# A change to a kernel

A Trainium2 kernel in raw Bass. Each change is traced through the code before it is run; then its result is given, and at the end why.

## The inputs

The reference program's inputs, by name, type and shape:

~~~text
x: float32 [16, 128, 256]
ctx_1024: float32 [16, 128, 256]
g_xattn: float32 [1]
g_ffn: float32 [1]
L0_ffn_router_w: float32 [256, 8]
L0_ffn_w1: float32 [8, 256, 1024]
L0_ffn_b1: float32 [8, 1024]
L0_ffn_w2: float32 [8, 1024, 256]
L0_ffn_b2: float32 [8, 256]
~~~

## The kernel

This version passes the check below.

~~~python
import math
from contextlib import ExitStack
import numpy as np
import concourse.bass as bass
from concourse import mybir
ALU = mybir.AluOpType
ACT = mybir.ActivationFunctionType
AX = mybir.AxisListType
F32 = mybir.dt.float32
BF16 = mybir.dt.bfloat16
I32 = mybir.dt.int32
U32 = mybir.dt.uint32
P = 128
B, S, D = 16, 128, 256
HEADS, HD = 16, 16
E, H, TOPK = 8, 1024, 2
TOKENS = B * S
DC = D // P
HC = H // P
TILES = TOKENS * TOPK // P + E - 1
TCOLS = TILES + 1
EPS = 1e-5
HOT = 4
SPARE = P
CQ, SQ, CK, SK = 0, D, 2 * D, 3 * D
IDENT = 4 * D
CAUSAL = IDENT + P
IOTA = CAUSAL + P
TOKEN1 = IOTA + P
SPARE1 = TOKEN1 + B
BELOW8 = SPARE1 + 1
NCONST = BELOW8 + E
IDENT_B, BEFORE_B, ONES_B, NCONST_B = 0, P, 2 * P, 3 * P
def constants():
    half = HD // 2
    base = (np.arange(0, HD, 2, dtype=np.float32) + np.float32(0.4 * HD)) / np.float32(1.4 * HD)
    pos = np.arange(S, dtype=np.float64)
    scale = base.astype(np.float64)[None, :] ** (pos / 512.0)[:, None]
    freq = (1.0 / 10000.0 ** (np.arange(half, dtype=np.float32) / np.float32(half))).astype(np.float32)
    angle = (pos[:, None].astype(np.float32) * freq[None, :]).astype(np.float64)
    gamma = (1.0 - np.exp(np.linspace(math.log(1 / 32), math.log(1 / 512), HEADS))).astype(np.float32)
    decay = gamma.astype(np.float64)[None, :] ** pos[:, None]
    c = np.zeros((P, NCONST), np.float32)
    for at_cos, at_sin, factor in ((CQ, SQ, decay[:, :, None] * scale[:, None, :]),
                                   (CK, SK, 1 / (decay[:, :, None] * scale[:, None, :]))):
        cos = np.cos(angle)[:, None, :] * factor
        sin = np.sin(angle)[:, None, :] * factor
        c[:, at_cos:at_cos + D] = np.stack([cos, cos], -1).reshape(S, D)
        c[:, at_sin:at_sin + D] = np.stack([-sin, sin], -1).reshape(S, D)
    c[:, IDENT:IDENT + P] = np.eye(P)
    c[:, CAUSAL:CAUSAL + P] = np.triu(np.ones((P, P)))
    c[:, IOTA:IOTA + P] = np.arange(P)
    c[:, TOKEN1:TOKEN1 + B] = 1 + np.arange(P)[:, None] + P * np.arange(B)
    c[:, SPARE1] = 1 + TOKENS + np.arange(P)
    c[:, BELOW8:BELOW8 + E] = np.arange(E) - E
    cb = np.zeros((P, NCONST_B), np.float32)
    cb[:, IDENT_B:IDENT_B + P] = np.eye(P)
    cb[:, BEFORE_B:BEFORE_B + P] = np.triu(np.ones((P, P)), 1)
    cb[:, ONES_B:ONES_B + P] = 1
    return c, cb
def swapped(ap):
    return ap.rearrange("p (a b) -> p a b", b=2)[:, :, ::-1]
def pairs(ap):
    return ap.rearrange("p (a b) -> p a b", b=2)
def build(nc, x, ctx, gates, router_w, w1, b1, w2, b2, const, const_b, out):
    with ExitStack() as stack:
        def sb(name, shape, dt):
            return stack.enter_context(nc.sbuf_tensor(name, shape, dt))
        def psum(name, shape, dt=F32):
            return stack.enter_context(nc.psum_tensor(name, shape, dt))
        def sem(name):
            return stack.enter_context(nc.semaphore(name))
        def sem2(name):
            return [sem(f"{name}{par}") for par in range(2)]
        x_rows = x.rearrange("b s d -> (b s) d")
        ctx_rows = ctx.rearrange("b s d -> (b s) d")
        w1_rows = w1.rearrange("e d h -> (e d) h")
        w2_rows = w2.rearrange("e h d -> (e h) d")
        normed_dram = nc.dram_tensor("normed_rows", [TOKENS, 2 * D], BF16, kind="Internal").ap()
        cst = sb("cst", [P, NCONST], F32)
        cstb = sb("cstb", [P, NCONST_B], BF16)
        gate = sb("gate", [P, 2], F32)
        minus_half = sb("minus_half", [P, 1], F32)
        rw = sb("rw", [P, DC, E], F32)
        b1c = sb("b1c", [P, E * HC], F32)
        zero_rows = sb("zero_rows", [P, D], F32)
        w1s = sb("w1s", [P, E * 2 * DC * H], BF16)
        w2s = sb("w2s", [P, E * 2 * HC * D], BF16)
        raw = sb("raw", [P, 4 * H], F32)
        raw1 = [raw[:, par * H:(par + 1) * H] for par in range(2)]
        raw2 = [raw[:, (2 + par) * H:(3 + par) * H] for par in range(2)]
        b2bc = raw[:, 0:E * D]
        act32 = raw[:, E * D:E * D + H]
        xin = [sb(f"xin{p}", [P, D], F32) for p in range(2)]
        cin = [sb(f"cin{p}", [P, D], F32) for p in range(2)]
        stats = sb("stats", [P, 6], F32)
        mean1 = sb("mean1", [P, 2], F32)
        veps1 = sb("veps1", [P, 1], F32)
        rstd1 = sb("rstd1", [P, 1], F32)
        xn = sb("xn", [P, D], F32)
        turn = sb("turn", [P, D], F32)
        kturn = sb("kturn", [P, D], F32)
        qrot = sb("qrot", [P, D], F32)
        krot = sb("krot", [P, D], F32)
        ksplit = sb("ksplit", [P, HEADS, 2, HD], BF16)
        qhi = sb("qhi", [P, HEADS, 2, HD], BF16)
        qlo = sb("qlo", [P, HEADS, 2, HD], BF16)
        kqT = sb("kqT", [P, 3, 4, P], BF16)
        smask = [sb(f"smask{j}", [P, 4, P], F32) for j in range(4)]
        halves = smask[0][:, :, :].rearrange("p g n -> p (g n)")[:, 0:NCONST_B]
        x1 = [sb(f"x1_{p}", [P, D], F32) for p in range(2)]
        stats2 = sb("stats2", [P, 6], F32)
        mean2 = sb("mean2", [P, 2], F32)
        veps2 = sb("veps2", [P, 1], F32)
        rstd2 = sb("rstd2", [P, 1], F32)
        x2n = sb("x2n", [P, D], F32)
        x2split = [sb(f"x2split{p}", [P, 2 * D], BF16) for p in range(2)]
        x2T = sb("x2T", [P, DC, P], F32)
        logits = sb("logits", [P, B * E], F32)
        others = sb("others", [P, B * E], F32)
        ties = sb("ties", [P, B * E], F32)
        first = sb("first", [P, B], F32)
        best = sb("best", [P, TOPK, B], F32)
        onehot = sb("onehot", [P, TOPK, B, E], F32)
        chosen = sb("chosen", [P, B + 1, E], BF16)
        count_i = sb("count_i", [P, E], I32)
        tiles_i = sb("tiles_i", [P, E], I32)
        tiles_f = sb("tiles_f", [P, E], F32)
        ends = sb("ends", [P, E], F32)
        starts = sb("starts", [P, E], F32)
        slot = sb("slot", [P, B, E], F32)
        slot_k = sb("slot_k", [P, TOPK, B, E], F32)
        slots = sb("slots", [P, TOPK * B], F32)
        slots_i = sb("slots_i", [P, TOPK * B], I32)
        tile_i = sb("tile_i", [P, TOPK * B], I32)
        tile_f = sb("tile_f", [P, TOPK * B], F32)
        lane_f = sb("lane_f", [P, TOPK * B], F32)
        gap = sb("gap", [P, B], F32)
        ratio = sb("ratio", [P, B], F32)
        total = sb("total", [P, B], F32)
        inverse = sb("inverse", [P, B], F32)
        weight = sb("weight", [P, TOPK * B], F32)
        lane_hot = [sb(f"lane_hot{n}", [P, P], F32) for n in range(HOT)]
        tile_hot = [sb(f"tile_hot{n}", [P, 2, TCOLS], F32) for n in range(HOT)]
        table = sb("table", [P, 2, TCOLS], F32)
        slot_gate = table[:, 1, :]
        row_less1 = sb("row_less1", [P, TCOLS], F32)
        empty = sb("empty", [P, TCOLS], F32)
        gather_row = sb("gather_row", [P, TCOLS], I32)
        scatter_row = sb("scatter_row", [P, TCOLS], I32)
        gather_now = [sb(f"gather_now{p}", [P, 1], I32) for p in range(2)]
        scatter_now = [sb(f"scatter_now{p}", [P, 1], I32) for p in range(2)]
        tile_ge = sb("tile_ge", [1, TCOLS, E], F32)
        tile_exp = sb("tile_exp", [1, TCOLS], F32)
        tile_expert = sb("tile_expert", [1, TCOLS], I32)
        rows_in = [sb(f"rows_in{p}", [P, 2 * D], BF16) for p in range(2)]
        rowsT = [sb(f"rowsT{p}", [P, 2, DC, P], BF16) for p in range(2)]
        ghi = [sb(f"ghi{p}", [P, HC, P], BF16) for p in range(2)]
        glo = [sb(f"glo{p}", [P, HC, P], BF16) for p in range(2)]
        ysum = sb("ysum", [P, D], F32)
        yout = [sb(f"yout{p}", [P, D], F32) for p in range(2)]
        bank = [psum(f"bank{n}", [P, 512]) for n in range(8)]
        sc_ps = bank[0:4]
        kq_ps = bank[4].bitcast(BF16) if hasattr(bank[4], "bitcast") else bank[4][:, :].bitcast(BF16)
        kq_ps = bank[4][:, :].bitcast(BF16)
        ql_ps = bank[5][:, :].bitcast(BF16)
        o_ps = bank[6]
        r_ps = bank[7]
        rank_ps = bank[0]
        table_ps = bank[1]
        h_ps = [[bank[0], bank[1]], [bank[2], bank[3]]]
        t_ps = bank[4][:, :].bitcast(BF16)
        y_ps = [bank[5], bank[6]]
        const_in, gates_in, b2_in = sem("const_in"), sem("gates_in"), sem("b2_in")
        zeros_set, zeros_out = sem("zeros_set"), sem("zeros_out")
        half_set, gates_ready, halves_ok = sem("half_set"), sem("gates_ready"), sem("halves_ok")
        halves_in = sem("halves_in")
        xc_in, raw_in = sem2("xc_in"), sem2("raw_in")
        stats1_ok, mean1_ok, veps1_ok, rstd1_ok = sem("stats1_ok"), sem("mean1_ok"), sem("veps1_ok"), sem("rstd1_ok")
        kterms, krot_ok, khi_ok, k_ok = sem("kterms"), sem("krot_ok"), sem("khi_ok"), sem("k_ok")
        xn_ok, qterms, qrot_ok, qhi_ok, q_ok = sem("xn_ok"), sem("qterms"), sem("qrot_ok"), sem("qhi_ok"), sem("q_ok")
        kqT_made, kqT_ok, qlT_ok = sem("kqT_made"), sem("kqT_ok"), sem("qlT_ok")
        score_made = sem("score_made")
        s0_ok, copied, selected = sem("s0_ok"), sem("copied"), sem("selected")
        pv_made, x1_ok = sem("pv_made"), sem("x1_ok")
        x1_out, x2_out = sem2("x1_out"), sem2("x2_out")
        stats2_ok, mean2_ok, veps2_ok, rstd2_ok = sem("stats2_ok"), sem("mean2_ok"), sem("veps2_ok"), sem("rstd2_ok")
        x2n_ok, x2hi_ok, x2lo_ok = sem("x2n_ok"), sem("x2hi_ok"), sem("x2lo_ok")
        x2T_made, x2T_ok, logit_made, logit_ok = sem("x2T_made"), sem("x2T_ok"), sem("logit_made"), sem("logit_ok")
        w1hi_ok, w1lo_ok, w2hi_ok, w2lo_ok = sem("w1hi_ok"), sem("w1lo_ok"), sem("w2hi_ok"), sem("w2lo_ok")
        route_step, chosen_ok, rank_made = sem("route_step"), sem("chosen_ok"), sem("rank_made")
        gap_ok, ratio_ok = sem("gap_ok"), sem("ratio_ok")
        hot_ok, hot_used = sem("hot_ok"), sem("hot_used")
        experts_ok, slots_ok = sem("experts_ok"), sem("slots_ok")
        gathered, scattered = sem2("gathered"), sem2("scattered")
        gather_set, scatter_set = sem("gather_set"), sem("scatter_set")
        rowsT_made, rowsT_ok = sem("rowsT_made"), sem("rowsT_ok")
        h_made, gelu_ok, ghi_ok, glo_ok = sem("h_made"), sem("gelu_ok"), sem("ghi_ok"), sem("glo_ok")
        y_made, ysum_ok, yout_ok = sem("y_made"), sem("ysum_ok"), sem("yout_ok")
        block = stack.enter_context(nc.Block())
        def over_sequences(eng, step):
            step(0, 0, 0)
            step(1, 0, 1)
            with eng.Fori(1, B // 2 - 1) as i:
                step(2 * i, i, 0)
                step(2 * i + 1, i, 1)
            step(B - 2, B // 2 - 1, 0)
            step(B - 1, B // 2 - 1, 1)
        def following(t, k, par):
            return t + 1, (k + 1 if par else k), 1 - par
        def w1_at(t, k, par):
            return k * (2 * DC * H) + par * H
        def w2_at(t, k, par):
            return k * (2 * HC * D) + par * H
        def own(eng, sem, value):
            if not isinstance(value, int):
                value = eng.lower_val(value)
            eng.wait_ge(const_in, 48)
            eng.wait_ge(sem, value)
        def is_first(t):
            return isinstance(t, int) and t == 0
        def is_last(t):
            return isinstance(t, int) and t == B - 1
        def over_tiles(eng, step):
            step(0, 0, 0)
            step(1, 0, 1)
            with eng.Fori(1, TILES // 2 - 1) as i:
                step(2 * i, i, 0)
                step(2 * i + 1, i, 1)
            for t in range(TILES - 3, TILES):
                step(t, t // 2, t % 2)
        @block.sync
        def _(sp):
            def load_seq(t, k, par):
                sp.dma_start(xin[par][:, :], x_rows[bass.ds(t * P, P), :]).then_inc(xc_in[par], 16)
                sp.dma_start(cin[par][:, :], ctx_rows[bass.ds(t * P, P), :]).then_inc(xc_in[par], 16)
            def load_raw(t, k, par):
                sp.dma_start(raw1[par], w1_rows[bass.ds(t * P, P), :]).then_inc(raw_in[par], 16)
                sp.dma_start(raw2[par].rearrange("p (c d) -> p c d", c=4),
                             w2_rows[bass.ds(t * 4 * P, 4 * P), :].rearrange("(c p) d -> p c d", p=P)
                             ).then_inc(raw_in[par], 16)
            load_seq(0, 0, 0)
            sp.dma_start(cst[:, :], const).then_inc(const_in, 16)
            sp.dma_start(halves[:, :], const_b).then_inc(halves_in, 16)
            sp.dma_start(gate[:, :], gates.to_broadcast([P, 2])).then_inc(gates_in, 16)
            sp.dma_start(rw[:, :, :], router_w.rearrange("(c p) e -> p c e", p=P)).then_inc(const_in, 16)
            sp.dma_start(b1c[:, :], b1).then_inc(const_in, 16)
            load_seq(1, 0, 1)
            load_raw(0, 0, 0)
            load_raw(1, 0, 1)
            sp.wait_ge(zeros_set, 1)
            sp.dma_start(out[TOKENS:TOKENS + SPARE, :], zero_rows[:, :]).then_inc(zeros_out, 16)
            def step(t, k, par):
                sp.wait_ge(x1_ok, t + 1)
                sp.dma_start(out[bass.ds(t * P, P), :], x1[par][:, :]).then_inc(x1_out[par], 16)
                if not (isinstance(t, int) and t >= B - 2):
                    load_seq(t + 2, k + 1, par)
                    sp.wait_ge(w1lo_ok, t + 1)
                    sp.wait_ge(w2lo_ok, t + 1)
                    load_raw(t + 2, k + 1, par)
                sp.wait_ge(x2lo_ok, t + 1)
                sp.dma_start(normed_dram[bass.ds(t * P, P), :], x2split[par][:, :]).then_inc(x2_out[par], 16)
            over_sequences(sp, step)
            sp.wait_ge(w1lo_ok, B)
            sp.wait_ge(w2lo_ok, B)
            sp.dma_start(b2bc, b2.to_broadcast([P, E * D])).then_inc(b2_in, 16)
            sp.wait_ge(scattered[0], 16 * (TILES // 2 + 1))
            sp.wait_ge(scattered[1], 16 * (TILES // 2))
        @block.gpsimd
        def _(pool):
            pool.memset(zero_rows[:, :], 0.0).then_inc(zeros_set, 1)
            pool.memset(minus_half[:, :], -0.5).then_inc(half_set, 1)
            pool.wait_ge(half_set, 1)
            def inverse_root(t, mean, mean_ok, veps, veps_ok, rstd, rstd_ok):
                own(pool, mean_ok, t + 1)
                pool.tensor_scalar(veps[:, :], mean[:, 1:2], EPS, None, ALU.add).then_inc(veps_ok, 1)
                pool.wait_ge(veps_ok, t + 1)
                pool.tensor_tensor(rstd[:, :], veps[:, :], minus_half[:, :], ALU.pow).then_inc(rstd_ok, 1)
            inverse_root(0, mean1, mean1_ok, veps1, veps1_ok, rstd1, rstd1_ok)
            def step(t, k, par):
                if not is_last(t):
                    inverse_root(t + 1, mean1, mean1_ok, veps1, veps1_ok, rstd1, rstd1_ok)
                for j in range(1, 4):
                    own(pool, copied, 3 * t + j)
                    pool.affine_select(out=smask[j][:, :, :], in_=smask[j][:, :, :], compare_op=ALU.is_ge,
                                       fill=0.0, base=0, pattern=[[0, 4], [1, P]],
                                       channel_multiplier=-1).then_inc(selected, 1)
                pool.wait_ge(w2hi_ok, t + 1)
                at = w2_at(t, k, par)
                pool.tensor_tensor(w2s[:, bass.ds(at + HC * D, H)], raw2[par], w2s[:, bass.ds(at, H)],
                                   ALU.subtract).then_inc(w2lo_ok, 1)
                inverse_root(t, mean2, mean2_ok, veps2, veps2_ok, rstd2, rstd2_ok)
            over_sequences(pool, step)
            def gather(t, k, par):
                pool.tensor_copy(gather_now[par][:, :], gather_row[:, bass.ds(t, 1)]).then_inc(gather_set, 1)
                own(pool, gather_set, t + 1)
                pool.indirect_dma_start(
                    out=rows_in[par][:, :], out_offset=None, in_=normed_dram,
                    in_offset=bass.IndirectOffsetOnAxis(ap=gather_now[par][:, :], axis=0),
                    bounds_check=TOKENS - 1).then_inc(gathered[par], 16)
            pool.wait_ge(slots_ok, 2)
            for par in range(2):
                pool.wait_ge(x2_out[par], 16 * (B // 2))
                pool.wait_ge(x1_out[par], 16 * (B // 2))
            pool.wait_ge(zeros_out, 16)
            gather(0, 0, 0)
            gather(1, 0, 1)
            def tile(t, k, par):
                if not (isinstance(t, int) and t >= TILES - 2):
                    pool.wait_ge(rowsT_made, t + 1)
                    gather(t + 2, k + 1, par)
                pool.tensor_copy(scatter_now[par][:, :], scatter_row[:, bass.ds(t, 1)]).then_inc(scatter_set, 1)
                pool.wait_ge(scatter_set, t + 1)
                pool.wait_ge(yout_ok, t + 1)
                own(pool, scattered[1 - par], 16 * (k + par))
                pool.indirect_dma_start(
                    out=out, out_offset=bass.IndirectOffsetOnAxis(ap=scatter_now[par][:, :], axis=0),
                    in_=yout[par][:, :], in_offset=None, bounds_check=TOKENS + SPARE - 1,
                    compute_op=ALU.add).then_inc(scattered[par], 16)
            over_tiles(pool, tile)
        @block.scalar
        def _(act):
            act.wait_ge(gates_in, 16)
            nc.scalar.activation(gate[:, :], gate[:, :], ACT.Tanh).then_inc(gates_ready, 1)
            act.wait_ge(halves_in, 16)
            nc.scalar.copy(cstb[:, :], halves[:, :]).then_inc(halves_ok, 1)
            def heads(ap):
                return ap.rearrange("p (h d) -> p h d", d=HD)
            def split_kq(t, k, par):
                act.wait_ge(kqT_made, 2 * t)
                act.wait_ge(krot_ok, t + 1)
                nc.scalar.copy(ksplit[:, :, 0, :], heads(krot[:, :])).then_inc(khi_ok, 1)
                act.wait_ge(qrot_ok, t + 1)
                nc.scalar.copy(qhi[:, :, :, :],
                               heads(qrot[:, :]).unsqueeze(2).to_broadcast([P, HEADS, 2, HD])).then_inc(qhi_ok, 1)
            def evacuate(t, k, par):
                act.wait_ge(kqT_made, 2 * (t + 1))
                nc.scalar.copy(kqT[:, 2, :, :], ql_ps[:, 0:4 * P]).then_inc(qlT_ok, 1)
            split_kq(0, 0, 0)
            evacuate(0, 0, 0)
            def step(t, k, par):
                for j in range(1, 4):
                    act.wait_ge(score_made, 4 * t + j + 1)
                    if not is_first(t):
                        act.wait_ge(pv_made, 4 * t + j - 3)
                    nc.scalar.copy(smask[j][:, :, :], sc_ps[j][:, :]).then_inc(copied, 1)
                if not is_first(t):
                    transposed_norm(t - 1)
                if not is_last(t):
                    split_kq(*following(t, k, par))
                act.wait_ge(raw_in[par], 32 * (k + 1))
                nc.scalar.copy(w2s[:, bass.ds(w2_at(t, k, par), H)], raw2[par]).then_inc(w2hi_ok, 1)
                nc.scalar.copy(w1s[:, bass.ds(w1_at(t, k, par), H)], raw1[par]).then_inc(w1hi_ok, 1)
                if not is_last(t):
                    evacuate(*following(t, k, par))
                act.wait_ge(x2n_ok, t + 1)
                act.wait_ge(x2_out[par], 16 * k)
                nc.scalar.copy(x2split[par][:, 0:D], x2n[:, :]).then_inc(x2hi_ok, 1)
            def transposed_norm(t):
                act.wait_ge(x2T_made, t + 1)
                nc.scalar.copy(x2T[:, :, :], r_ps[:, 0:D]).then_inc(x2T_ok, 1)
            over_sequences(act, step)
            transposed_norm(B - 1)
            act.wait_ge(gap_ok, 1)
            nc.scalar.activation(ratio[:, :], gap[:, :], ACT.Exp).then_inc(ratio_ok, 1)
            act.wait_ge(experts_ok, 1)
            act.wait_ge(w1lo_ok, B)
            act.wait_ge(w2lo_ok, B)
            def tile(t, k, par):
                e = act.value_load(tile_expert[0:1, bass.ds(t, 1)], min_val=0, max_val=E - 1)
                for half in range(2):
                    act.wait_ge(h_made, 2 * t + half + 1)
                    act.wait_ge(glo_ok, 2 * t + half - 1 if half else 2 * t)
                    for c in range(4 * half, 4 * half + 4):
                        last = nc.scalar.activation(act32[:, c * P:(c + 1) * P],
                                                    h_ps[par][half][:, c % 4 * P:(c % 4 + 1) * P],
                                                    ACT.Gelu, bias=b1c[:, bass.ds(e * HC + c, 1)])
                    last.then_inc(gelu_ok, 1)
            over_tiles(act, tile)
        @block.vector
        def _(dve):
            dve.wait_ge(const_in, 48)
            dve.wait_ge(gates_ready, 1)
            def statistics(t, data, stat, stat_ok, mean, mean_ok):
                nc.vector.bn_stats(stat[:, :], data).then_inc(stat_ok, 1)
                own(dve, stat_ok, t + 1)
                nc.vector.bn_aggr(mean[:, :], stat[:, :]).then_inc(mean_ok, 1)
            def heads(ap):
                return ap.rearrange("p (h d) -> p h d", d=HD)
            def prepare_k(t, k, par):
                dve.wait_ge(xc_in[par], 32 * (k + 1))
                statistics(t, xin[par][:, :], stats, stats1_ok, mean1, mean1_ok)
                dve.wait_ge(khi_ok, t)
                nc.vector.tensor_tensor(krot[:, :], cin[par][:, :], cst[:, CK:CK + D], ALU.mult).then_inc(kterms, 1)
                nc.vector.tensor_tensor(pairs(kturn[:, :]), swapped(cin[par][:, :]), pairs(cst[:, SK:SK + D]),
                                        ALU.mult).then_inc(kterms, 1)
                dve.wait_ge(kterms, 2 * (t + 1))
                nc.vector.tensor_tensor(krot[:, :], krot[:, :], kturn[:, :], ALU.add).then_inc(krot_ok, 1)
            def prepare_q(t, k, par):
                dve.wait_ge(rstd1_ok, t + 1)
                nc.vector.tensor_scalar(xn[:, :], xin[par][:, :], mean1[:, 0:1], rstd1[:, 0:1],
                                        ALU.subtract, ALU.mult).then_inc(xn_ok, 1)
                dve.wait_ge(xn_ok, t + 1)
                nc.vector.tensor_tensor(qrot[:, :], xn[:, :], cst[:, CQ:CQ + D], ALU.mult).then_inc(qterms, 1)
                nc.vector.tensor_tensor(pairs(turn[:, :]), swapped(xn[:, :]), pairs(cst[:, SQ:SQ + D]),
                                        ALU.mult).then_inc(qterms, 1)
                dve.wait_ge(qterms, 2 * (t + 1))
                nc.vector.tensor_tensor(qrot[:, :], qrot[:, :], turn[:, :], ALU.add).then_inc(qrot_ok, 1)
                dve.wait_ge(khi_ok, t + 1)
                nc.vector.tensor_tensor(ksplit[:, :, 1, :], heads(krot[:, :]), ksplit[:, :, 0, :],
                                        ALU.subtract).then_inc(k_ok, 1)
                dve.wait_ge(qhi_ok, t + 1)
                nc.vector.tensor_tensor(qlo[:, :, :, :],
                                        heads(qrot[:, :]).unsqueeze(2).to_broadcast([P, HEADS, 2, HD]),
                                        qhi[:, :, :, :], ALU.subtract).then_inc(q_ok, 1)
            def evacuate(t, k, par):
                dve.wait_ge(kqT_made, 2 * t + 1)
                nc.vector.tensor_copy(kqT[:, 0:2, :, :], kq_ps[:, 0:8 * P]).then_inc(kqT_ok, 1)
            def keep_logits(t):
                dve.wait_ge(logit_made, t + 1)
                nc.vector.tensor_copy(logits[:, bass.ds(t * E, E)], r_ps[:, D:D + E]).then_inc(logit_ok, 1)
            prepare_k(0, 0, 0)
            prepare_q(0, 0, 0)
            evacuate(0, 0, 0)
            def step(t, k, par):
                if not is_last(t):
                    prepare_k(*following(t, k, par))
                dve.wait_ge(score_made, 4 * t + 1)
                nc.vector.tensor_tensor(smask[0][:, :, :], sc_ps[0][:, :].rearrange("p (g n) -> p g n", g=4),
                                        cst[:, CAUSAL:CAUSAL + P].unsqueeze(1).to_broadcast([P, 4, P]),
                                        ALU.mult).then_inc(s0_ok, 1)
                if not is_last(t):
                    prepare_q(*following(t, k, par))
                    evacuate(*following(t, k, par))
                if not is_first(t):
                    keep_logits(t - 1)
                dve.wait_ge(pv_made, 4 * (t + 1))
                dve.wait_ge(x1_out[par], 16 * k)
                nc.vector.scalar_tensor_tensor(out=x1[par][:, :], in0=o_ps[:, 0:D], scalar=gate[:, 0:1],
                                               in1=xin[par][:, :], op0=ALU.mult, op1=ALU.add).then_inc(x1_ok, 1)
                dve.wait_ge(x1_ok, t + 1)
                statistics(t, x1[par][:, :], stats2, stats2_ok, mean2, mean2_ok)
                dve.wait_ge(w1hi_ok, t + 1)
                at = w1_at(t, k, par)
                nc.vector.tensor_tensor(w1s[:, bass.ds(at + DC * H, H)], raw1[par], w1s[:, bass.ds(at, H)],
                                        ALU.subtract).then_inc(w1lo_ok, 1)
                dve.wait_ge(rstd2_ok, t + 1)
                dve.wait_ge(x2T_made, t)
                nc.vector.tensor_scalar(x2n[:, :], x1[par][:, :], mean2[:, 0:1], rstd2[:, 0:1],
                                        ALU.subtract, ALU.mult).then_inc(x2n_ok, 1)
                dve.wait_ge(x2hi_ok, t + 1)
                nc.vector.tensor_tensor(x2split[par][:, D:2 * D], x2n[:, :], x2split[par][:, 0:D],
                                        ALU.subtract).then_inc(x2lo_ok, 1)
            over_sequences(dve, step)
            keep_logits(B - 1)
            steps = 0
            def then(ins):
                nonlocal steps
                steps += 1
                ins.then_inc(route_step, 1)
                dve.wait_ge(route_step, steps)
            def by_sequence(ap):
                return ap.rearrange("p (b e) -> p b e", e=E)
            def over_experts(ap):
                return ap.unsqueeze(2).to_broadcast([P, B, E])
            below8 = cst[:, BELOW8:BELOW8 + E].unsqueeze(1).to_broadcast([P, B, E])
            dve.wait_ge(logit_ok, B)
            for choice in range(TOPK):
                left = logits if choice == 0 else others
                then(nc.vector.tensor_reduce(best[:, choice, :], by_sequence(left[:, :]), AX.X, ALU.max))
                then(nc.vector.tensor_tensor(by_sequence(ties[:, :]), by_sequence(left[:, :]),
                                             over_experts(best[:, choice, :]), ALU.is_equal))
                then(nc.vector.tensor_tensor(by_sequence(ties[:, :]), by_sequence(ties[:, :]), below8, ALU.mult))
                then(nc.vector.tensor_reduce(first[:, :], by_sequence(ties[:, :]), AX.X, ALU.min))
                then(nc.vector.tensor_tensor(onehot[:, choice, :, :], below8, over_experts(first[:, :]),
                                             ALU.is_equal))
                if choice == 0:
                    then(nc.vector.scalar_tensor_tensor(
                        out=others[:, :], in0=onehot[:, 0, :, :].rearrange("p b e -> p (b e)"), scalar=-3e38,
                        in1=logits[:, :], op0=ALU.mult, op1=ALU.add))
            nc.vector.tensor_tensor(gap[:, :], best[:, 1, :], best[:, 0, :], ALU.subtract).then_inc(gap_ok, 1)
            nc.vector.memset(chosen[:, B, :], 0.0).then_inc(chosen_ok, 1)
            nc.vector.tensor_tensor(chosen[:, 0:B, :], onehot[:, 0, :, :], onehot[:, 1, :, :],
                                    ALU.add).then_inc(chosen_ok, 1)
            dve.wait_ge(ratio_ok, 1)
            then(nc.vector.tensor_scalar(total[:, :], ratio[:, :], 1.0, None, ALU.add))
            then(nc.vector.reciprocal(inverse[:, :], total[:, :]))
            then(nc.vector.tensor_scalar(weight[:, 0:B], inverse[:, :], gate[:, 1:2], None, ALU.mult))
            then(nc.vector.tensor_tensor(weight[:, B:2 * B], weight[:, 0:B], ratio[:, :], ALU.mult))
            dve.wait_ge(rank_made, 1)
            then(nc.vector.tensor_scalar(count_i[:, :], rank_ps[:, B * E:(B + 1) * E], float(P - 1), None, ALU.add))
            then(nc.vector.tensor_scalar(tiles_i[:, :], count_i[:, :], 7, None, ALU.arith_shift_right))
            then(nc.vector.tensor_copy(tiles_f[:, :], tiles_i[:, :]))
            then(nc.vector.tensor_tensor_scan(ends[:, :], tiles_f[:, :], tiles_f[:, :], 0.0, ALU.add, ALU.bypass))
            then(nc.vector.tensor_tensor(starts[:, :], ends[:, :], tiles_f[:, :], ALU.subtract))
            then(nc.vector.tensor_tensor(
                tile_ge[:, :, :], cst[0:1, IOTA:IOTA + TCOLS].unsqueeze(2).to_broadcast([1, TCOLS, E]),
                ends[0:1, :].unsqueeze(1).to_broadcast([1, TCOLS, E]), ALU.is_ge))
            then(nc.vector.tensor_reduce(tile_exp[:, :], tile_ge[:, :, :], AX.X, ALU.add))
            nc.vector.tensor_scalar(tile_expert[:, :], tile_exp[:, :], float(E - 1), None,
                                    ALU.min).then_inc(experts_ok, 1)
            then(nc.vector.tensor_scalar(starts[:, :], starts[:, :], float(P), None, ALU.mult))
            then(nc.vector.tensor_tensor(slot[:, :, :], rank_ps[:, 0:B * E].rearrange("p (b e) -> p b e", e=E),
                                         starts[:, :].unsqueeze(1).to_broadcast([P, B, E]), ALU.add))
            for choice in range(TOPK):
                then(nc.vector.tensor_tensor(slot_k[:, choice, :, :], onehot[:, choice, :, :], slot[:, :, :],
                                             ALU.mult))
            then(nc.vector.tensor_reduce(slots[:, :], slot_k[:, :, :, :].rearrange("p k b e -> p (k b) e"),
                                         AX.X, ALU.add))
            then(nc.vector.tensor_copy(slots_i[:, :], slots[:, :]))
            then(nc.vector.tensor_scalar(tile_i[:, :], slots_i[:, :], 7, None, ALU.arith_shift_right))
            then(nc.vector.tensor_copy(tile_f[:, :], tile_i[:, :]))
            then(nc.vector.scalar_tensor_tensor(out=lane_f[:, :], in0=tile_f[:, :], scalar=-float(P),
                                                in1=slots[:, :], op0=ALU.mult, op1=ALU.add))
            def hot(pair, seq, n):
                nc.vector.tensor_scalar(lane_hot[n][:, :], cst[:, IOTA:IOTA + P], lane_f[:, bass.ds(pair, 1)],
                                        None, ALU.is_equal).then_inc(hot_ok, 1)
                nc.vector.tensor_scalar(tile_hot[n][:, 0, :], cst[:, IOTA:IOTA + TCOLS],
                                        tile_f[:, bass.ds(pair, 1)], cst[:, bass.ds(TOKEN1 + seq, 1)],
                                        ALU.is_equal, ALU.mult).then_inc(hot_ok, 1)
                nc.vector.tensor_scalar(tile_hot[n][:, 1, :], cst[:, IOTA:IOTA + TCOLS],
                                        tile_f[:, bass.ds(pair, 1)], weight[:, bass.ds(pair, 1)],
                                        ALU.is_equal, ALU.mult).then_inc(hot_ok, 1)
            for n in range(HOT):
                hot(n, n, n)
            for choice in range(TOPK):
                with dve.Fori(0 if choice else 1, B // HOT) as i:
                    for n in range(HOT):
                        dve.wait_ge(hot_used, (choice * (B // HOT) + i - 1) * HOT + n + 1)
                        hot(choice * B + i * HOT + n, i * HOT + n, n)
            dve.wait_ge(hot_used, TOPK * B)
            then(nc.vector.tensor_copy(table[:, :, :], table_ps[:, 0:2 * TCOLS]))
            then(nc.vector.tensor_scalar(row_less1[:, :], table[:, 0, :], -1.0, None, ALU.add))
            then(nc.vector.tensor_scalar(empty[:, :], table[:, 0, :], 0.0, cst[:, SPARE1:SPARE1 + 1],
                                         ALU.is_equal, ALU.mult))
            nc.vector.tensor_scalar(gather_row[:, :], row_less1[:, :], 0.0, None, ALU.max).then_inc(slots_ok, 1)
            nc.vector.tensor_tensor(scatter_row[:, :], row_less1[:, :], empty[:, :], ALU.add).then_inc(slots_ok, 1)
            def rows_transposed(t, k, par):
                dve.wait_ge(rowsT_made, t + 1)
                nc.vector.tensor_copy(rowsT[par][:, :, :, :], t_ps[:, 0:4 * P]).then_inc(rowsT_ok, 1)
            dve.wait_ge(b2_in, 16)
            dve.wait_ge(experts_ok, 1)
            rows_transposed(0, 0, 0)
            rows_transposed(1, 0, 1)
            def tile(t, k, par):
                e = dve.value_load(tile_expert[0:1, bass.ds(t, 1)], min_val=0, max_val=E - 1)
                for half in range(2):
                    c = slice(4 * half, 4 * half + 4)
                    piece = act32[:, 4 * half * P:4 * (half + 1) * P].rearrange("p (c n) -> p c n", c=4)
                    dve.wait_ge(gelu_ok, 2 * t + half + 1)
                    nc.vector.tensor_copy(ghi[par][:, c, :], piece).then_inc(ghi_ok, 1)
                    dve.wait_ge(ghi_ok, 2 * t + half + 1)
                    nc.vector.tensor_tensor(glo[par][:, c, :], piece, ghi[par][:, c, :],
                                            ALU.subtract).then_inc(glo_ok, 1)
                if not (isinstance(t, int) and t >= TILES - 2):
                    rows_transposed(t + 2, k + 1, par)
                dve.wait_ge(y_made, t + 1)
                nc.vector.tensor_tensor(ysum[:, :], y_ps[par][:, 0:D], b2bc[:, bass.ds(e * D, D)],
                                        ALU.add).then_inc(ysum_ok, 1)
                dve.wait_ge(ysum_ok, t + 1)
                dve.wait_ge(scattered[par], 16 * k)
                nc.vector.tensor_scalar(yout[par][:, :], ysum[:, :], slot_gate[:, bass.ds(t, 1)], None,
                                        ALU.mult).then_inc(yout_ok, 1)
            over_tiles(dve, tile)
        @block.tensor
        def _(pe):
            pe.wait_ge(const_in, 48)
            pe.wait_ge(halves_ok, 1)
            identity_b = cstb[:, IDENT_B:IDENT_B + P]
            def transpose_kq(t, k, par):
                pe.wait_ge(kqT_ok, t)
                pe.wait_ge(k_ok, t + 1)
                pe.wait_ge(q_ok, t + 1)
                for g in range(4):
                    nc.tensor.transpose(kq_ps[:, g * P:(g + 1) * P],
                                        ksplit[:, 4 * g:4 * g + 4, :, :].rearrange("p h s d -> p (h s d)"), identity_b)
                for g in range(4):
                    last = nc.tensor.transpose(kq_ps[:, (4 + g) * P:(5 + g) * P],
                                               qhi[:, 4 * g:4 * g + 4, :, :].rearrange("p h s d -> p (h s d)"),
                                               identity_b)
                last.then_inc(kqT_made, 1)
                pe.wait_ge(qlT_ok, t)
                for g in range(4):
                    last = nc.tensor.transpose(ql_ps[:, g * P:(g + 1) * P],
                                               qlo[:, 4 * g:4 * g + 4, :, :].rearrange("p h s d -> p (h s d)"),
                                               identity_b)
                last.then_inc(kqT_made, 1)
            def scores(t):
                pe.wait_ge(kqT_ok, t + 1)
                pe.wait_ge(qlT_ok, t + 1)
                for j in range(4):
                    rows = slice(32 * j, 32 * j + 32)
                    if j == 0:
                        pe.wait_ge(s0_ok, t)
                    elif not is_first(t):
                        pe.wait_ge(copied, 3 * t + j - 3)
                    for g in range(4):
                        to = sc_ps[j][:, g * P:(g + 1) * P]
                        nc.tensor.matmul(to, kqT[rows, 0, g, :], kqT[rows, 1, g, :], start=True, stop=False)
                        last = nc.tensor.matmul(to, kqT[rows, 0, g, :], kqT[rows, 2, g, :], start=False, stop=True)
                    last.then_inc(score_made, 1)
            def values(t, par, j):
                if j == 0:
                    pe.wait_ge(s0_ok, t + 1)
                    pe.wait_ge(x1_ok, t)
                else:
                    pe.wait_ge(selected, 3 * t + j)
                for g in range(4):
                    h = 4 * g + j
                    last = nc.tensor.matmul(o_ps[:, h * HD:(h + 1) * HD], smask[j][:, g, :],
                                            cin[par][:, h * HD:(h + 1) * HD], start=True, stop=True)
                last.then_inc(pv_made, 1)
            def transpose_normed(t):
                pe.wait_ge(x2n_ok, t + 1)
                pe.wait_ge(logit_ok, t)
                for d in range(DC):
                    last = nc.tensor.transpose(r_ps[:, d * P:(d + 1) * P], x2n[:, d * P:(d + 1) * P],
                                               cst[:, IDENT:IDENT + P])
                last.then_inc(x2T_made, 1)
            def router(t):
                pe.wait_ge(x2T_ok, t + 1)
                for d in range(DC):
                    last = nc.tensor.matmul(r_ps[:, D:D + E], x2T[:, d, :], rw[:, d, :],
                                            start=(d == 0), stop=(d == DC - 1))
                last.then_inc(logit_made, 1)
            transpose_kq(0, 0, 0)
            def step(t, k, par):
                scores(t)
                if not is_first(t):
                    transpose_normed(t - 1)
                values(t, par, 0)
                if not is_first(t):
                    router(t - 1)
                values(t, par, 1)
                if not is_last(t):
                    transpose_kq(*following(t, k, par))
                values(t, par, 2)
                values(t, par, 3)
            over_sequences(pe, step)
            transpose_normed(B - 1)
            router(B - 1)
            pe.wait_ge(chosen_ok, 2)
            for ahead in range(1, B + 1):
                nc.tensor.matmul(rank_ps[:, ahead * E:(B + 1) * E], cstb[:, ONES_B:ONES_B + P],
                                 chosen[:, 0:B + 1 - ahead, :].rearrange("p b e -> p (b e)"),
                                 start=(ahead == 1), stop=False, skip_group_check=True)
            last = nc.tensor.matmul(rank_ps[:, 0:(B + 1) * E], cstb[:, BEFORE_B:BEFORE_B + P],
                                    chosen[:, :, :].rearrange("p b e -> p (b e)"),
                                    start=False, stop=True, skip_group_check=True)
            last.then_inc(rank_made, 1)
            def invert(pair, n, first, last):
                pe.wait_ge(hot_ok, 3 * (pair + 1))
                nc.tensor.matmul(table_ps[:, 0:2 * TCOLS], lane_hot[n][:, :],
                                 tile_hot[n][:, :, :].rearrange("p a b -> p (a b)"),
                                 start=first, stop=last).then_inc(hot_used, 1)
            for n in range(HOT):
                invert(n, n, n == 0, False)
            with pe.Fori(1, TOPK * B // HOT - 1) as i:
                for n in range(HOT):
                    invert(i * HOT + n, n, False, False)
            for n in range(HOT):
                invert(TOPK * B - HOT + n, n, False, n == HOT - 1)
            def transpose_rows(t, k, par):
                pe.wait_ge(gathered[par], 16 * (k + 1))
                pe.wait_ge(rowsT_ok, t)
                for n in range(4):
                    last = nc.tensor.transpose(t_ps[:, n * P:(n + 1) * P], rows_in[par][:, n * P:(n + 1) * P],
                                               identity_b)
                last.then_inc(rowsT_made, 1)
            def hidden(t, k, par, e):
                pe.wait_ge(rowsT_ok, t + 1)
                for half in range(2):
                    for c in range(4 * half, 4 * half + 4):
                        n = 0
                        for wpart, xpart in ((0, 0), (0, 1), (1, 0)):
                            for d in range(DC):
                                last = nc.tensor.matmul(
                                    h_ps[par][half][:, c % 4 * P:(c % 4 + 1) * P],
                                    w1s[:, bass.ds(e * (2 * DC * H) + (wpart * DC + d) * H + c * P, P)],
                                    rowsT[par][:, xpart, d, :], start=(n == 0), stop=(n == 3 * DC - 1))
                                n += 1
                    last.then_inc(h_made, 1)
            def output(t, k, par, e):
                for c in range(HC):
                    if c == 0:
                        pe.wait_ge(glo_ok, 2 * t + 1)
                    if c == 4:
                        pe.wait_ge(glo_ok, 2 * t + 2)
                    for gpart, wpart in ((ghi, 0), (ghi, 1), (glo, 0)):
                        last = nc.tensor.matmul(
                            y_ps[par][:, 0:D], gpart[par][:, c, :],
                            w2s[:, bass.ds(e * (2 * HC * D) + (wpart * HC + c) * D, D)],
                            start=(c == 0 and wpart == 0 and gpart is ghi), stop=(c == HC - 1 and gpart is glo))
                last.then_inc(y_made, 1)
            pe.wait_ge(experts_ok, 1)
            pe.wait_ge(w1lo_ok, B)
            pe.wait_ge(w2lo_ok, B)
            transpose_rows(0, 0, 0)
            transpose_rows(1, 0, 1)
            def expert(t):
                return pe.value_load(tile_expert[0:1, bass.ds(t, 1)], min_val=0, max_val=E - 1)
            hidden(0, 0, 0, expert(0))
            def tile(t, k, par):
                if not (isinstance(t, int) and t == TILES - 1):
                    hidden(*following(t, k, par), expert(t + 1))
                if not (isinstance(t, int) and t >= TILES - 2):
                    transpose_rows(t + 2, k + 1, par)
                output(t, k, par, expert(t))
            over_tiles(pe, tile)
def kernel(x, ctx_1024, g_xattn, g_ffn, L0_ffn_router_w, L0_ffn_w1, L0_ffn_b1, L0_ffn_w2, L0_ffn_b2):
    import concourse.bacc as bacc
    from concourse.bass_utils import run_bass_kernel_spmd
    const, const_b = constants()
    arrays = {
        "x_in": np.ascontiguousarray(x),
        "ctx_in": np.ascontiguousarray(ctx_1024),
        "gates_in_": np.concatenate([np.asarray(g_xattn), np.asarray(g_ffn)]).reshape(1, 2),
        "router_in": np.ascontiguousarray(L0_ffn_router_w),
        "w1_in": np.ascontiguousarray(L0_ffn_w1),
        "b1_in": np.ascontiguousarray(np.asarray(L0_ffn_b1).reshape(E * HC, P).T),
        "w2_in": np.ascontiguousarray(L0_ffn_w2),
        "b2_in_": np.ascontiguousarray(np.asarray(L0_ffn_b2).reshape(1, E * D)),
        "const_in_": const,
        "const_b_in_": const_b,
    }
    nc = bacc.Bacc("TRN2", target_bir_lowering=False, num_devices=1)
    args = [nc.dram_tensor(n, a.shape, mybir.dt.from_np(a.dtype), kind="ExternalInput").ap() for n, a in arrays.items()]
    out = nc.dram_tensor("out_rows", [TOKENS + SPARE, D], F32, kind="ExternalOutput").ap()
    build(nc, *args, out)
    result = run_bass_kernel_spmd(nc, [arrays], core_ids=[0])
    return result.results[0]["out_rows"][:TOKENS].reshape(B, S, D)
~~~

## The check

Each version is built for the chip and then run in the instruction-level simulator with its race detector on. The run must end, and the outputs must be finite and agree with the reference within bounds. A version can fail by a data race, a semaphore race, a deadlock, NaN or inf, wrong values, a read of memory that it has not written, or a refusal by the build. The simulator fills memory that was never written with NaN and refuses most reads of bytes that still belong to an earlier tile. The race detector takes semaphore waits and drains, with what follows from them, as order. Queue order serves between TensorE's matmuls and transposes, except in the row-tile case below; on another engine it does not order a compute instruction's write after an earlier compute instruction's read, whatever the distance. It also counts as data races, when nothing orders them, two engines on one PSUM bank and 32-partition quadrant, reads included; two matmuls from different row tiles of one tiling mode into one bank and quadrant; and two Pool instructions in which different Q7 cores both read or both write the same 16 partitions, the cores being counted from each operand's start partition. A wait on an engine's compute instruction covers its earlier compute instructions. Most reads of SBUF or PSUM bytes last written under another tensor's name are refused, padding included.

## Change 1, to the kernel above

~~~diff
--- before.py
+++ after.py
@@ -305,10 +305,12 @@
             pool.wait_ge(zeros_out, 16)
             gather(0, 0, 0)
             gather(1, 0, 1)
+            pool.wait_ge(rowsT_made, 1)
+            gather(2, 1, 0)
             def tile(t, k, par):
-                if not (isinstance(t, int) and t >= TILES - 2):
-                    pool.wait_ge(rowsT_made, t + 1)
-                    gather(t + 2, k + 1, par)
+                if not (isinstance(t, int) and t >= TILES - 3):
+                    pool.wait_ge(rowsT_made, t + 2)
+                    gather(*following(t + 2, k + 1, par))
                 pool.tensor_copy(scatter_now[par][:, :], scatter_row[:, bass.ds(t, 1)]).then_inc(scatter_set, 1)
                 pool.wait_ge(scatter_set, t + 1)
                 pool.wait_ge(yout_ok, t + 1)
@@ -541,27 +543,35 @@
             dve.wait_ge(b2_in, 16)
             dve.wait_ge(experts_ok, 1)
             rows_transposed(0, 0, 0)
-            rows_transposed(1, 0, 1)
-            def tile(t, k, par):
+            def split(t, par, half):
+                c = slice(4 * half, 4 * half + 4)
+                piece = act32[:, 4 * half * P:4 * (half + 1) * P].rearrange("p (c n) -> p c n", c=4)
+                dve.wait_ge(gelu_ok, 2 * t + half + 1)
+                nc.vector.tensor_copy(ghi[par][:, c, :], piece).then_inc(ghi_ok, 1)
+                dve.wait_ge(ghi_ok, 2 * t + half + 1)
+                nc.vector.tensor_tensor(glo[par][:, c, :], piece, ghi[par][:, c, :],
+                                        ALU.subtract).then_inc(glo_ok, 1)
+            def weigh(t, k, par):
                 e = dve.value_load(tile_expert[0:1, bass.ds(t, 1)], min_val=0, max_val=E - 1)
-                for half in range(2):
-                    c = slice(4 * half, 4 * half + 4)
-                    piece = act32[:, 4 * half * P:4 * (half + 1) * P].rearrange("p (c n) -> p c n", c=4)
-                    dve.wait_ge(gelu_ok, 2 * t + half + 1)
-                    nc.vector.tensor_copy(ghi[par][:, c, :], piece).then_inc(ghi_ok, 1)
-                    dve.wait_ge(ghi_ok, 2 * t + half + 1)
-                    nc.vector.tensor_tensor(glo[par][:, c, :], piece, ghi[par][:, c, :],
-                                            ALU.subtract).then_inc(glo_ok, 1)
-                if not (isinstance(t, int) and t >= TILES - 2):
-                    rows_transposed(t + 2, k + 1, par)
+                if not is_first(t):
+                    dve.wait_ge(yout_ok, t)
                 dve.wait_ge(y_made, t + 1)
                 nc.vector.tensor_tensor(ysum[:, :], y_ps[par][:, 0:D], b2bc[:, bass.ds(e * D, D)],
                                         ALU.add).then_inc(ysum_ok, 1)
                 dve.wait_ge(ysum_ok, t + 1)
-                dve.wait_ge(scattered[par], 16 * k)
+                if not (isinstance(t, int) and t < 2):
+                    dve.wait_ge(scattered[par], 16 * k)
                 nc.vector.tensor_scalar(yout[par][:, :], ysum[:, :], slot_gate[:, bass.ds(t, 1)], None,
                                         ALU.mult).then_inc(yout_ok, 1)
+            def tile(t, k, par):
+                split(t, par, 0)
+                if not (isinstance(t, int) and t == TILES - 1):
+                    rows_transposed(*following(t, k, par))
+                split(t, par, 1)
+                if not is_first(t):
+                    weigh(t - 1, k if par else k - 1, 1 - par)
             over_tiles(dve, tile)
+            weigh(TILES - 1, TILES // 2, 0)
         @block.tensor
         def _(pe):
             pe.wait_ge(const_in, 48)
@@ -696,10 +706,10 @@
             pe.wait_ge(w1lo_ok, B)
             pe.wait_ge(w2lo_ok, B)
             transpose_rows(0, 0, 0)
-            transpose_rows(1, 0, 1)
             def expert(t):
                 return pe.value_load(tile_expert[0:1, bass.ds(t, 1)], min_val=0, max_val=E - 1)
             hidden(0, 0, 0, expert(0))
+            transpose_rows(1, 0, 1)
             def tile(t, k, par):
                 if not (isinstance(t, int) and t == TILES - 1):
                     hidden(*following(t, k, par), expert(t + 1))
~~~

### Trace

1. The hunks in order.
   - Pool prologue: adds `pool.wait_ge(rowsT_made, 1)` and `gather(2, 1, 0)`. It touches gather_now[0], rows_in[0], gather_set and gathered[0].
   - Pool tile: tile t now waits for rowsT_made t+2 and gathers tile t+3, skipped from TILES - 3.
   - Vector: rows_transposed(1) leaves the prologue. The body becomes split(t, 0), rows_transposed(t+1), split(t, 1), weigh(t-1), with one weigh after the loop. It touches ghi, glo, rowsT, act32, ysum, yout and banks 4, 5 and 6.
   - Vector weigh: adds a wait on yout_ok, and the scattered wait is skipped for integer t < 2.
   - Tensor: transpose_rows(1) moves behind hidden(0).

2. Index ranges. TILES = 4096/128 + 7 = 39, TCOLS = 40. `over_tiles` runs 0, 1, then i = 1..17 (tiles 2..35), then 36, 37, 38. Pool gathers 0, 1, 2, then t+3 for t = 0..35, giving 3..38: each tile once. `following(t + 2, k + 1, par)` gives (3,1,1) at t=0, (4,2,0) at t=1 and (38,19,0) at t=35, k=17, par=1. Parity and k agree, and column 38 lies inside 40. gather_set reaches t+1 at gather(t), since the gathers keep ascending order.

3. Does an early gather overwrite rows_in or gather_now? gather(2) reuses parity 0 after rowsT_made 1, which transpose_rows(0) gives after `pe.wait_ge(gathered[par], 16 * (k + 1))`. So the earlier DMA has landed and its rows have been read. gather(t+3) reuses the slots of tile t+1, and rowsT_made t+2 is exactly tile t+1's transpose. At t=35 that is rowsT_made 37, tile 36. One gather at most is in flight per gathered semaphore, and tensor's wait for the former count precedes the next increment. No mixed completion count arises.

4. Vector coverage. rows_transposed runs for 0, then following(t) for t = 0..37, reaching 38. Tensor transposes 0, 1, then t+2 for t = 0..36, also 38. Weigh runs 0 at tile 1, 1..34 in the loop, 35, 36, 37 at tiles 36..38, then 38. For even t the argument k-1 with parity 1 is right: t=2 gives weigh(1,0,1). For odd t=3, k=1 gives weigh(2,1,0). The final weigh(38,19,0) waits for scattered[0] 304 = 16*19, the scatters of 0..36 even; weigh(37,18,1) waits for 288, the scatters 1..35 odd. Both are reachable.

5. Can the start block? Tensor: transpose_rows(0), hidden(0) after rowsT_ok 1, transpose_rows(1), then hidden(1), which needs rowsT_ok 2. Vector reaches rows_transposed(1) after split(0,0), needing gelu_ok 1, hence h_made 1 from hidden(0). That was issued earlier. rowsT_made 2 comes from transpose_rows(1), whose gather stands in the Pool prologue. hidden(1) then runs; transpose_rows(2) needs gather(2), also in the prologue, and rowsT_ok 2. output(0) needs glo_ok 2, from split(0,1). That half needs hidden(0)'s second half.

6. A middle trip, t=10. hidden(11) needs rowsT_ok 12, given in vector tile 10 after split(10,0). That split needs hidden(10), from tensor tile 9, and rowsT_made 12 comes from transpose_rows(11), also tile 9. transpose_rows(11) needs gather(11), in Pool tile 8 ahead of scatter 8. Reaching Pool tile 8 needs scatter 7, hence yout_ok 8 from weigh(7) in vector tile 8. weigh(7) needs y_made 8, output(7) in tensor tile 7. Every edge points backward. weigh(9) in vector tile 10 needs output(9), tensor tile 9, which waits only for glo_ok 20 from split(9,1). No cycle.

7. The end: vector tile 38 needs hidden(38), issued in tensor tile 37, and then weigh(37) needs output(37). The last weigh needs output(38), fed by glo_ok 78 from split(38,1). Pool's last scatter needs yout_ok 39, and sync needs scattered counts 20 and 19. All are produced.

8. rowsT: does rows_transposed(t+1) overwrite what hidden(t-1) still reads? It follows the wait for gelu_ok 2t+1, which implies h_made 2t+1 and so a completed part of hidden(t). Hidden(t-1) came earlier on tensor. At t=0 the target rowsT[1] has no earlier reader. Bank 4 is also clean: transpose_rows(t+2) waits for rowsT_ok t+2, the copy of tile t+1, while transpose_rows(1) waits for rowsT_ok 1.

9. ghi and glo: split(t) replaces tile t-2's values. The removed order was a weigh of tile t-1 before split(t). Now tile t-1 ends with weigh(t-2), whose `dve.wait_ge(y_made, t + 1)` is y_made t-1, so output(t-2) has finished. At t=2, weigh(0) waited for y_made 1. Vector's own earlier read of ghi is covered too: scalar's gelu waits for glo_ok 2t before giving gelu_ok 2t+1.

10. y_ps: output(t) writes the bank that weigh(t-2) reads. output(t) first waits for glo_ok 2t+1, from split(t,0), which follows weigh(t-2) on vector. A wait covers the earlier instructions there. weigh(t-1) running beside output(t) uses the other of banks 5 and 6. The next writer, output(t+1), waits for split(t+1,0), after weigh(t-1).

11. ysum and yout: a write of ysum must follow the former yout's read, and queue order alone would not serve. The new `dve.wait_ge(yout_ok, t)` gives that; weigh(1) waits for 1. The scattered wait protects yout from tile 2. Dropping it for weigh(0) loses only a threshold of zero, and weigh(1), in the loop with a runtime index, waits for a register value of 0. Neither buffer has an earlier scatter.

12. act32 and h_ps: scalar waits for glo_ok 2t before both halves, so act32 is free of tile t-1. hidden(t+1) reuses the banks of t-1 after output(t-1), which waited for glo_ok 2t, hence gelu on t-1 has finished. hidden(0) still waits for rowsT_ok 1, after vector's reads of banks 0 and 1. The moved transposes use bank 4, apart from hidden's banks.

13. Operands: no new shape, dtype or engine appears. The expert is loaded inside weigh at its own t, so b2 and slot_gate columns match tile t-1. split does not use e. Runtime `k - 1` and `2*i - 1` have the form of i - 1 and t - 1 used elsewhere in the printed code, and their smallest values are 0 and 1.

14. Weighing: the pipeline shift keeps counts, parities and data pairing. The riskiest new access is split(t) overwriting ghi/glo while only weigh(t-2) has run; the y_made wait in weigh closes it, and output(t)'s glo_ok wait closes the matching PSUM risk. No fault remains, so the forecast is a pass.

Verdict before the run: it passes the check (chance of passing: 93 in 100).

### Result

The version passed the check.

## Why change 1 passed

A near version failed with a data race:

~~~text
RaceCondition: Single-core race (core 0)
WRITE(ysum) without proper synchronization with prior op READ(ysum) which is DVE instruction #727, but this WRITE is only synchronized with DVE instructions through #726.
Prior Instruction I-2134 : DVE TensorScalarPtr wait:S[scattered1]>=288 out=[dt.float32@yout1_set:[[256, 128], [1, 256]]] in=[dt.float32@ysum_set:[[256, 128], [1, 256]], dt.float32@table_set+77:[[80, 128], [1, 1]]] op0=AluOpType.mult reverse0=False op1=AluOpType.bypass reverse1=False apply_transpose=False is_tensor_scalar_addr=False is_scalar_tensor_tensor=False is_tensor_tensor_scan=False negate_second_output=False  update:S[yout_ok]++1
[cut]
~~~

From that version to this one:

~~~diff
--- before.py
+++ after.py
@@ -554,4 +554,6 @@
             def weigh(t, k, par):
                 e = dve.value_load(tile_expert[0:1, bass.ds(t, 1)], min_val=0, max_val=E - 1)
+                if not is_first(t):
+                    dve.wait_ge(yout_ok, t)
                 dve.wait_ge(y_made, t + 1)
                 nc.vector.tensor_tensor(ysum[:, :], y_ps[par][:, 0:D], b2bc[:, bass.ds(e * D, D)],
~~~

The easiest break is the reuse of `ysum`. The check's rule is that Vector queue order does not put a write after an earlier read.

In the passing kernel each tile's `dve.wait_ge(ghi_ok, 2 * t + half + 1)` stood between two weighings. A wait on an engine's compute instruction covers its earlier compute instructions, so it also covered the previous tile's `yout` read.

After the change such waits still separate the weighings inside `over_tiles`. At the end, however, tile 38 closes with weigh(37) and `weigh(TILES - 1, TILES // 2, 0)` follows with no split between. The last weigh's y_made 39 leads back only to glo_ok 78, issued before weigh(37).

The near version's message shows this pair: the prior read waits for `S[scattered1]>=288`, 16*18, and feeds `yout1`, which is weigh(37). Vector is known complete only through #726, likely the `ysum` add that `ysum_ok` waits for; the read is #727.

The added `dve.wait_ge(yout_ok, t)` is 38 at that point and waits for that read. Elsewhere it repeats an order that already holds.

On a chip. No chip run of this version is shown, and a pass in the simulator leaves that open.

The trace in hindsight. The forecast was right. Step 11 decided it: it names the `ysum` write after the former `yout` read, says queue order would not serve, and closes it with `dve.wait_ge(yout_ok, t)`. It does not say that only the step from weigh(37) to weigh(38) depends on that line. Step 14 ranks the `ghi`/`glo` overwrite as riskiest, while the near version failed on `ysum`. The run also settles steps 5 to 7: nothing blocks.

To carry over. When a pipeline shift splits a loop body and adds a tail call, check each single-buffered scratch tile at the tail, where two calls run back to back without the intermediate waits that ordered a write after an earlier read.
